# A change to a kernel

A Trainium2 kernel in raw Bass. Each change is traced through the code before it is run; then its result is given, and at the end why.

## The inputs

From the reference program:

~~~python
kernel_name = 'mk_macaron_d1_jaxref_r8_fc5962'
_drawn_inputs = setup_inputs
def setup_inputs(seed: int=0):
    np.random.seed(seed)
    _w = jnp.asarray
    def _L0_attn_setup():
        import jax, jax.numpy as jnp
        import numpy as np
        B, S, D, H = (2, 256, 128, 16)
        HD = D // H
        MAX_BIAS = 8.0
        def _alibi_bias(T, Sk, dtype):
            slopes = (2.0 ** (-MAX_BIAS / H)) ** jnp.arange(1, H + 1, dtype=dtype)
            qpos = jnp.arange(T)[:, None]
            kpos = jnp.arange(Sk)[None, :]
            rel = -jnp.abs(kpos - qpos).astype(dtype)
            return slopes[:, None, None] * rel[None]
        key = jax.random.key(seed)
        ks = jax.random.split(key, 5)
        sc = 1.0 / np.sqrt(D)
        return {'x': jax.random.normal(ks[0], (B, S, D), jnp.float32), 'Wq': jax.random.normal(ks[1], (D, D), jnp.float32) * sc, 'bq': jnp.zeros((D,), jnp.float32), 'Wk': jax.random.normal(ks[2], (D, D), jnp.float32) * sc, 'bk': jnp.zeros((D,), jnp.float32), 'Wv': jax.random.normal(ks[3], (D, D), jnp.float32) * sc, 'bv': jnp.zeros((D,), jnp.float32), 'Wo': jax.random.normal(ks[4], (D, D), jnp.float32) * sc, 'bo': jnp.zeros((D,), jnp.float32)}
    _L0_attn_in = _L0_attn_setup()
    def _L0_ffn_setup():
        import jax, jax.numpy as jnp
        import numpy as np
        B, T, D, E, TOP_K = (4, 512, 128, 8, 2)
        CAPACITY_FACTOR = 1.5
        key = jax.random.key(seed)
        k1, k2, k3 = jax.random.split(key, 3)
        x = jax.random.normal(k1, (B, T, D), dtype=jnp.float32)
        Wr = jax.random.normal(k2, (E, D), dtype=jnp.float32) * 0.02
        We = jax.random.normal(k3, (E, D, D), dtype=jnp.float32) * 0.02
        return {'x': x, 'Wr': Wr, 'We': We}
    _L0_ffn_in = _L0_ffn_setup()
    _d = {'L0_attn_x': _L0_attn_in['x'], 'L0_attn_Wq': _L0_attn_in['Wq'], 'L0_attn_bq': _L0_attn_in['bq'], 'L0_attn_Wk': _L0_attn_in['Wk'], 'L0_attn_bk': _L0_attn_in['bk'], 'L0_attn_Wv': _L0_attn_in['Wv'], 'L0_attn_bv': _L0_attn_in['bv'], 'L0_attn_Wo': _L0_attn_in['Wo'], 'L0_attn_bo': _L0_attn_in['bo'], 'L0_ffn_Wr': _L0_ffn_in['Wr'], 'L0_ffn_We': _L0_ffn_in['We']}
    _x0 = _d['L0_attn_x']
    _d['L0_attn_x'] = jax.random.normal(jax.random.fold_in(jax.random.key(seed), 1), (16, 512, 128), dtype=_x0.dtype)
    del _x0
    return _d
def setup_inputs(seed=0):
    import zlib
    import numpy as np
    out = dict(_drawn_inputs(seed))
    spreads = {'L0_attn_bq': (0.0, 0.333),
     'L0_attn_bk': (0.0, 0.8),
     'L0_attn_bv': (0.0, 0.1),
     'L0_attn_bo': (0.0, 0.1)}
    factors = {}
    for name, (base, spread) in spreads.items():
        noise = np.random.default_rng([zlib.crc32(name.encode()), seed]).standard_normal(out[name].shape)
        drawn = base * np.exp(spread * noise) if base else spread * noise
        out[name] = jnp.asarray(drawn.astype(out[name].dtype))
    for name, factor in factors.items():
        out[name] = (out[name] * factor).astype(out[name].dtype)
    return out
~~~

## The kernel

This version passes the check below. Parts that the changes do not touch are left out, as marked.

~~~python
from contextlib import ExitStack
import numpy as np
import concourse.bass as bass
from concourse import mybir
F32 = mybir.dt.float32
U32 = mybir.dt.uint32
BF16 = mybir.dt.bfloat16
ALU = mybir.AluOpType
ACT = mybir.ActivationFunctionType
AX = mybir.AxisListType
P = 128
NSEQ, S, D = 16, 512, 128
T = S // P
H, HD = 16, 8
E, TOP_K = 8, 2
# ... lines 16 to 31 left out
GROUPS = H // 4
VW = 32
VS = 16
# ... lines 35 to 42 left out
def after(b, n):
    return not isinstance(b, int) or b > n
class Consts:
    def __init__(self, nc, ctx):
# ... lines 47 to 50 left out
        before = (i[:, None] < i[None, :]).astype(np.float64)
# ... lines 52 to 64 left out
        self.ident = f[:, 0:P]
# ... lines 66 to 71 left out
        at = np.arange(S) % P
# ... lines 73 to 93 left out
def moe_layer(nc, tag, x, consts, Wr, We, x_in=None, out=None, ahead=None):
    with ExitStack() as ctx:
        def sb(name, shape, dt=F32):
            return ctx.enter_context(nc.sbuf_tensor(f"{tag}_{name}", shape, dt))
        def ps(name, shape):
            return ctx.enter_context(nc.psum_tensor(f"{tag}_{name}", shape, F32))
        def sem(name):
            return ctx.enter_context(nc.semaphore(f"{tag}_{name}"))
# ... lines 102 to 108 left out
        hn = sb("hn", [P, T, D])
        hT = [sb(f"hT{i}", [P, S]) for i in range(2)]
        L = sb("L", [P, T, E])
# ... lines 112 to 124 left out
        HE = E // 2
# ... lines 126 to 178 left out
        def _(sp):
            if x_in is not None:
                src = x_in.rearrange("b (t p) d -> p (b t) d", p=P)
                def load(b, u):
                    sp.dma_start(sequence(b), src[:, bass.ds(b * T, T), :]).then_inc(x_loaded[u], DMA)
                load(0, 0)
                for dst, c in consts.loads:
                    sp.dma_start(dst[:], c).then_inc(consts.placed, DMA)
                load(1, 1)
            sp.dma_start(we[:], We.rearrange("e d f -> d e f")).then_inc(w_in, DMA)
            with nc.allow_non_contiguous_dma(reason="the router's 1024 weights, once"):
                sp.dma_start(wrT[:], Wr.rearrange("e d -> d e")).then_inc(w_in, DMA)
            if x_in is not None:
                with sp.Fori(1, NSEQ // 2) as i:
                    for u in range(2):
                        sp.wait_ge(x_loaded[u], i * DMA)
# ... lines 195 to 197 left out
            if out is not None:
                dst = out.rearrange("b (t p) d -> p (b t) d", p=P)
                with sp.Fori(0, NSEQ - 1) as b:
                    sp.wait_ge(part_step, b * (3 * T) + (3 * T + 1))
                    sp.dma_start(dst[:, bass.ds(b * T, T), :], sequence(b)).then_inc(stored, DMA)
                sp.wait_ge(part_step, NSEQ * 3 * T)
                sp.dma_start(dst[:, (NSEQ - 1) * T:NSEQ * T, :], sequence(NSEQ - 1)).then_inc(stored, DMA)
                sp.wait_ge(stored, NSEQ * DMA)
        @block.tensor
        def _(pe):
            def turn_h(b, par):
# ... lines 209 to 211 left out
                for t in range(T):
                    mm = nc.tensor.transpose(hT_ps[:, t * P:(t + 1) * P], hn[:, t, :], consts.ident)
                mm.then_inc(hT_out, 1)
            def logits(b, par):
# ... lines 216 to 218 left out
                for t in range(T):
                    mm = nc.tensor.matmul(route_ps[:, 0, t, :], hT[par][:, t * P:(t + 1) * P], wrT[:],
                                          start=True, stop=True)
                mm.then_inc(logits_out, 1)
            def places(b):
                pe.wait_ge(route_step, b * RT + PICKED)
                nc.tensor.matmul(route_ps[:, 1, :, :], consts.before_b, picks[:], start=True, stop=False)
                for s in range(1, T):
                    mm = nc.tensor.matmul(route_ps[:, 1, s:T, :], consts.ones_b, picks[:, 0:T - s, :],
                                          start=False, stop=(s == T - 1))
                mm.then_inc(places_out, 1)
# ... lines 230 to 234 left out
            def experts_hi(b, par, t):
                if after(b, 0) or t >= 2:
                    pe.wait_ge(scaled_done, b * T + t - 1)
                nc.tensor.matmul(hi_ps[t % 2][:], hT[par][:, t * P:(t + 1) * P], we[:, HE:E, :],
                                 start=True, stop=True).then_inc(hi_out, 1)
            def step(b, par, half, this, next1, next2):
                if next1:
                    turn_h(b + 1, 1 - par)
                if this:
                    experts_lo(b, par, 0)
                    experts_hi(b, par, 0)
                if next1:
                    logits(b + 1, 1 - par)
                if this:
                    for t in (1, 2):
# ... lines 250 to 259 stand in the diff
        @block.scalar
        def _(act):
            def normalise(b, par):
                act.wait_ge(nmr_done, b + 1)
                if after(b, 0):
                    act.wait_ge(hT_out, b)
                for t in range(T):
                    ins = nc.scalar.activation(hn[:, t, :], xt(b, t), ACT.Identity,
                                               bias=nmr[:, t:t + 1], scale=rstd[:, t:t + 1])
                ins.then_inc(hn_done, 1)
            def copy_hT(b, par):
# ... lines 271 to 273 left out
                nc.scalar.activation(hT[par][:], hT_ps[:], ACT.Copy).then_inc(hT_copied, 1)
            def exp_gap(b):
                act.wait_ge(route_step, b * RT + GAP)
                nc.scalar.activation(egap[:], gap[:], ACT.Exp).then_inc(egap_done, 1)
            def scale_products(b, par, t):
# ... lines 279 to 283 left out
                for e in range(HE):
                    ins = nc.scalar.activation(scaled[t % 2][:, e, :], hi_ps[t % 2][:, e, :], ACT.Copy,
                                               scale=gates[par][:, t, HE + e:HE + e + 1])
# ... lines 287 to 305 left out
        def _(pool):
            def take_root(b):
# ... lines 308 to 310 left out
                nc.gpsimd.tensor_tensor(rstd[:], veps[:], consts.half_neg, ALU.pow).then_inc(rstd_done, 1)
            def sum_parts(b, t):
                n = b * T + t
                pool.wait_ge(scaled_done, n + 1)
                nc.gpsimd.tensor_tensor(part2[t % 2][:], scaled[t % 2][:, 0:2, :], scaled[t % 2][:, 2:4, :],
                                        ALU.add).then_inc(part_step, 1)
# ... lines 317 to 321 left out
                nc.gpsimd.tensor_tensor(part1[t % 2][:], part2[t % 2][:, 0, :], part2[t % 2][:, 1, :],
                                        ALU.add).then_inc(part_step, 1)
            def add_parts(b, t):
                pool.wait_ge(part_step, (b * T + t) * 3 + 2)
                pool.wait_ge(acc_step, added(b, t, HE - 1))
                nc.gpsimd.tensor_tensor(xt(b, t), xt(b, t), part1[t % 2][:], ALU.add).then_inc(part_step, 1)
# ... lines 328 to 333 left out
            pool.wait_ge(consts.placed, consts.N_PLACED)
# ... lines 335 to 340 left out
        def _(dve):
# ... lines 342 to 360 left out
            def shift_mean(b):
                dve.wait_ge(rstd_done, b + 1)
                nc.vector.scalar_tensor_tensor(out=nmr[:], in0=mean_var[:, :, 0], scalar=-1.0, in1=rstd[:],
                                               op0=ALU.mult, op1=ALU.mult).then_inc(nmr_done, 1)
# ... lines 365 to 367 left out
            def route(b, par, n):
                done = b * RT
                if n == 0:
                    dve.wait_ge(logits_out, b + 1)
                    nc.vector.tensor_copy(L[:], route_ps[:, 0]).then_inc(route_step, 1)
# ... lines 373 to 392 left out
                elif n == 4:
                    dve.wait_ge(route_step, done + 6)
                    nc.vector.tensor_tensor(picks[:], first[:], second[:], ALU.add).then_inc(route_step, 1)
                elif n == 5:
                    dve.wait_ge(egap_done, b + 1)
                    nc.vector.tensor_scalar(den[:], egap[:], 1.0, 2.0, ALU.add, ALU.mult).then_inc(route_step, 1)
                    nc.vector.tensor_tensor(g2[:], second[:], over_e(egap[:].unsqueeze(2)), ALU.mult).then_inc(
                        route_step, 1)
                elif n == 6:
                    dve.wait_ge(route_step, done + 9)
                    nc.vector.reciprocal(w1[:], den[:])
                    nc.vector.tensor_tensor(g12[:], g2[:], first[:], ALU.add).then_inc(route_step, 1)
                elif n == 7:
                    dve.wait_ge(route_step, done + 10)
                    nc.vector.tensor_tensor(gw[:], g12[:], over_e(w1[:].unsqueeze(2)), ALU.mult).then_inc(
                        route_step, 1)
                elif n == 8:
# ... lines 410 to 413 left out
                    nc.vector.scalar_tensor_tensor(out=gates[par][:], in0=route_ps[:, 1], scalar=float(CAP),
                                                   in1=gw[:], op0=ALU.is_lt, op1=ALU.mult).then_inc(
                        route_step, 1)
            def add_expert(b, par, t, e):
                if e > 0:
                    dve.wait_ge(acc_step, added(b, t, e - 1))
                nc.vector.scalar_tensor_tensor(out=xt(b, t), in0=lo_ps[t][:, e, :],
                                               scalar=gates[par][:, t, e:e + 1], in1=xt(b, t),
                                               op0=ALU.mult, op1=ALU.add).then_inc(acc_step, 1)
# ... lines 423 to 449 left out
            dve.wait_ge(consts.placed, consts.N_PLACED)
            statistics(0, 0, 0)
            aggregate(0)
            add_eps(0)
            shift_mean(0)
            all_steps(dve, step)
# ... lines 456 to 466 stand in the diff
             (2, 8): "normalise0", (2, 9): "normalise1", (2, 10): "normalise2", (3, 0): "normalise3"}
FINISH = {(3, 3): "add_output"}
PV_AFTER = {3: 0, 5: 1, 7: 2, 9: 3}
MAX_UNITS = 11
EXP_UNITS = 10
MASK_UNITS = 4
# ... lines 473 to 481 left out
class AttentionOperands:
    def __init__(self, nc, ctx, consts, Wq, bq, Wk, bk, Wv, bv, Wo, bo):
        def sb(name, shape, dt=F32):
            return ctx.enter_context(nc.sbuf_tensor(f"att_{name}", shape, dt))
        self.nc, self.consts = nc, consts
        self.w = {n: sb(n, [P, D]) for n in ("wq", "wk", "wv", "wo")}
        self.weights = list(zip(self.w.values(), (Wq, Wk, Wv, Wo)))
        self.bq_col, self.bk_col = sb("bq_col", [P, 1]), sb("bk_col", [P, 1])
        self.bv_col, self.bo_rows = sb("bv_col", [P, 1]), sb("bo_rows", [P, D])
# ... lines 491 to 498 left out
    def load(self, eng):
        for dst, src in self.weights:
            eng.dma_start(dst[:], src).then_inc(self.weights_in, DMA)
        bq, bk, bv, bo = self.biases
        eng.dma_start(self.bq_col[:], bq.rearrange("(p a) -> p a", a=1)).then_inc(self.weights_in, DMA)
        eng.dma_start(self.bk_col[:], bk.rearrange("(p a) -> p a", a=1)).then_inc(self.weights_in, DMA)
        eng.dma_start(self.bv_col[:], bv.rearrange("(p a) -> p a", a=1)).then_inc(self.weights_in, DMA)
        eng.dma_start(self.bo_rows[:], bo.partition_broadcast(P)).then_inc(self.weights_in, DMA)
        for i in range(2):
            for ab in range(2):
                r = ab * SIDE
                eng.dma_start(self.q_st[i][r + ALIBI_ROW:r + SIDE], self.consts.q_rows).then_inc(self.rows_in, DMA)
                eng.dma_start(self.k_st[i][r + ALIBI_ROW:r + SIDE], self.consts.k_rows[ab]).then_inc(self.rows_in, DMA)
# ... lines 512 to 519 left out
def attention(nc, x, consts, ops):
    scratch = nc.dram_tensor("qk_parts", [2, 2, len(Q_PARTS), 2, HD, PAIRS, S], BF16, kind="Internal").ap()
    w, q_st, k_st, v = ops.w, ops.q_st, ops.k_st, ops.v
    bq_col, bk_col, bv_col, bo_rows = ops.bq_col, ops.bk_col, ops.bv_col, ops.bo_rows
    with ExitStack() as ctx:
        def sb(name, shape, dt=F32):
            return ctx.enter_context(nc.sbuf_tensor(f"att_{name}", shape, dt))
        def ps(name, shape):
            return ctx.enter_context(nc.psum_tensor(f"att_{name}", shape, F32))
        def sem(name):
            return ctx.enter_context(nc.semaphore(f"att_{name}"))
# ... lines 531 to 536 left out
        hn = sb("hn", [P, T, D])
        hT = both(lambda i: sb(f"hT{i}", [P, S]))
        qk = both(lambda i: sb(f"qk{i}", [P, S]))
        rest = both(lambda i: sb(f"rest{i}", [P, S]))
        parts = both(lambda i: sb(f"parts{i}", [P, 3, S], BF16))
        neg_max = both(lambda i: sb(f"neg_max{i}", [P, 2, 2, PAIRS // 2, T], BF16))
        shift = sb("shift", [T * H // 2, P], BF16)
        probs = both(lambda i: sb(f"probs{i}", [P, EXP_UNITS, S]))
        oT = sb("oT", [P, S])
        rden = sb("rden", [P, T, PAIRS])
        bv_cols = sb("bv_cols", [P, P])
        out_bias = sb("out_bias", [P, D])
# ... lines 549 to 559 stand in the diff
        bn_done, stats_done, eps_added = sem("bn_done"), sem("stats_done"), sem("eps_added")
        rstd_done = sem("rstd_done")
        nmr_done = sem("nmr_done")
# ... lines 563 to 566 left out
        scratch_in = both(lambda i: both(lambda s: sem(f"scratch_in{i}{s}")))
        stack_in = both(lambda i: both(lambda hf: sem(f"stack_in{i}{hf}")))
        shift_in = both(lambda i: both(lambda hf: sem(f"shift_in{i}{hf}")))
# ... lines 570 to 603 stand in the diff
        def sequence(b):
            return x[:, bass.ds(b * (T * D), T * D)].rearrange("p (t d) -> p t d", d=D)
        def all_steps(eng, step):
            for b in range(-3, 2):
                step(b, b % 2, b // 2)
            with eng.Fori(1, NSEQ // 2 - 2) as i:
# ... lines 610 to 615 left out
        def walk(b, par, half, on_max=None, on_exp=None, on_pv=None, on_side=None, on_prepare=None):
            for g in range(GROUPS):
                for n in range(MAX_UNITS):
# ... lines 619 to 628 left out
                    if on_side and n in SIDE_WORK[g] and present(b, SIDE_WORK[g][n]):
                        on_side(b, par, half, SIDE_WORK[g][n])
                    if on_pv and n in PV_AFTER:
                        if g > 0 and there(b):
                            on_pv(b, par, g - 1, PV_AFTER[n])
                        if g == 0 and there(b - 1):
                            on_pv(b - 1, 1 - par, GROUPS - 1, PV_AFTER[n])
        def dve_splits(b, which):
            return isinstance(b, int) and b == 0 and which == "k"
# ... lines 638 to 644 stand in the diff
                ins = ops_of.tensor_scalar(parts[s][:, 0], qk[s][:], 1.0, 1.0, ALU.mult, ALU.mult)
            elif n == 1:
                eng.wait_ge(split_step[s], b * 4 + 1)
                ins = ops_of.tensor_tensor(rest[s][:], qk[s][:], parts[s][:, 0], ALU.subtract)
            elif n == 2:
                eng.wait_ge(split_step[s], b * 4 + 2)
                eng.sem_inc(passed, 1)
                ins = ops_of.tensor_scalar(parts[s][:, 1], rest[s][:], 1.0, 1.0, ALU.mult, ALU.mult)
            else:
                eng.wait_ge(split_step[s], b * 4 + 3)
# ... lines 655 to 657 left out
        def _(sp):
            def store_parts(b, par, half, side):
                for part, terms in enumerate(PART_TERMS[side]):
                    sp.wait_ge(split_step[side], b * 4 + (1, 3, 4)[part])
                    dst = scratch[par, side, terms].rearrange("t u d r s -> (u d r) t s")
                    sp.dma_start(dst, parts[side][:, part].unsqueeze(1).to_broadcast(list(dst.shape))).then_inc(
                        scratch_in[par][side], DMA)
# ... lines 665 to 671 stand in the diff
                    if hf == 0:
                        sp.wait_ge(scratch_in[par][side], half * (SCRATCH_DMAS * DMA) + SCRATCH_DMAS * DMA)
                    for ab in range(2):
# ... lines 675 to 681 stand in the diff
            def step(b, par, half):
                if there(b):
                    place_shift(b, par, half, 1)
# ... lines 685 to 691 left out
                    stack(b + 2, par, half + 1, 1)
            all_steps(sp, step)
        @block.tensor
# ... lines 695 to 736 stand in the diff
                    pe.wait_ge(masked, b * NK + (g + 1) * MASK_UNITS)
# ... lines 738 to 744 stand in the diff
                                          probs[g % 2][:, n, c:c + S - j * P], start=(ab == 0 and j == 0),
                                          stop=(ab == 1 and j == T - 1))
# ... lines 747 to 851 stand in the diff
                t = int(what[-1])
# ... lines 853 to 859 stand in the diff
                walk(b, par, half, None, exponentiate, copy_values, side, normalise)
            act.wait_ge(ops.weights_in, ops.N_WEIGHTS)
            nc.scalar.activation(bq_scaled[:], bq_col[:], ACT.Copy, scale=HD ** -0.5).then_inc(bias_scaled, 1)
            act.wait_ge(bias_scaled, 1)
            all_steps(act, step)
        @block.gpsimd
        def _(pool):
# ... lines 867 to 873 stand in the diff
                    views = [group[:, 8:10, 0:3:2, :].rearrange("p n a c -> p (n a) c")]
                else:
                    views = [group[:, n - 3:n + 1, a, :] for a in ((0,) if n == 3 else (0, 3))]
# ... lines 877 to 879 left out
            def prepare(b, par, half, what):
# ... lines 881 to 883 left out
                elif what == "take_root":
# ... lines 885 to 887 left out
                    nc.gpsimd.tensor_tensor(rstd[:], veps[:], consts.half_neg, ALU.pow).then_inc(rstd_done, 1)
                elif what == "add_bias":
                    pool.wait_ge(hn_done, b * T + T)
                    seq = sequence(b)
                    if not after(b, 0):
                        pool.wait_ge(bias_ready, 1)
# ... lines 894 to 900 stand in the diff
            def step(b, par, half):
                walk(b, par, half, on_exp=mask, on_prepare=prepare)
            pool.wait_ge(ops.weights_in, ops.N_WEIGHTS)
            all_steps(pool, step)
        @block.vector
# ... lines 906 to 917 stand in the diff
                elif what == "statistics":
                    if after(b, 0):
                        dve.wait_ge(nmr_done, b)
# ... lines 921 to 923 left out
                elif what == "aggregate":
# ... lines 925 to 929 left out
                elif what == "add_eps":
                    dve.wait_ge(stats_done, b + 1)
                    if after(b, 0):
                        dve.wait_ge(rstd_done, b)
                    nc.vector.tensor_scalar(veps[:], mean_var[:, :, 1], EPS, 0.0, ALU.add, ALU.add).then_inc(eps_added, 1)
                elif what == "shift_mean":
                    dve.wait_ge(rstd_done, b + 1)
# ... lines 937 to 959 stand in the diff
        x = ctx.enter_context(nc.sbuf_tensor("x", [P, NSEQ * T * D], F32))
        consts = Consts(nc, ctx)
        ops = AttentionOperands(nc, ctx, consts, Wq, bq, Wk, bk, Wv, bv, Wo, bo)
        moe_layer(nc, "moe1", x, consts, Wr, We, x_in=x_in, ahead=ops)
        attention(nc, x, consts, ops)
        moe_layer(nc, "moe2", x, consts, Wr, We, out=out)
_INS = ["L0_attn_x", "L0_attn_Wq", "L0_attn_bq", "L0_attn_Wk", "L0_attn_bk", "L0_attn_Wv", "L0_attn_bv",
        "L0_attn_Wo", "L0_attn_bo", "L0_ffn_Wr", "L0_ffn_We"]
def kernel(**inputs):
# ... lines 969 to 976 left out
    args = [nc.dram_tensor(n, list(a.shape), mybir.dt.from_np(a.dtype), kind="ExternalInput").ap()
            for n, a in arrays.items()]
    args.append(nc.dram_tensor("out", [NSEQ, S, D], F32, kind="ExternalOutput").ap())
# ... lines 980 to 982 left out
~~~

## The check

Each version is built for the chip and then run in the instruction-level simulator with its race detector on. The run must end, and the outputs must be finite and agree with the reference within bounds. A version can fail by a data race, a semaphore race, a deadlock, NaN or inf, wrong values, a read of memory that it has not written, or a refusal by the build. The simulator fills memory that was never written with NaN and refuses most reads of bytes that still belong to an earlier tile.

## Change 1, to the kernel above

~~~diff
--- before.py
+++ after.py
@@ -250,10 +250,9 @@
                         experts_lo(b, par, t)
                         experts_hi(b, par, t)
                     experts_lo(b, par, 3)
+                    experts_hi(b, par, 3)
                 if next1:
                     places(b + 1)
-                if this:
-                    experts_hi(b, par, 3)
             pe.wait_ge(consts.placed, consts.N_PLACED)
             pe.wait_ge(w_in, 2 * DMA)
             all_steps(pe, step)
@@ -456,11 +455,12 @@
             for e in (2, 3):
                 add_expert(NSEQ - 1, 1, T - 1, e)
 SIDE_WORK = [
-    {2: "project_q", 4: "shift_hi", 8: "project_k"},
-    {1: "turn_o1", 6: "project_v"},
-    {1: "turn_o", 6: "shift_lo", 10: "output"},
-    {1: "turn_o0", 8: "turn_h"},
+    {2: "project_q", 4: "shift_hi", 7: "project_k"},
+    {1: "turn_o1", 5: "project_v"},
+    {1: "turn_o", 5: "shift_lo", 9: "output"},
+    {1: "turn_o0", 7: "turn_h"},
 ]
+DVE_SIDE = ("turn_o0", "turn_o1")
 PREPARE = {(0, 5): "split_q0", (0, 6): "split_q1", (0, 7): "split_q2", (0, 8): "split_q3",
            (0, 10): "split_k0", (1, 0): "split_k1", (1, 1): "split_k2", (1, 2): "split_k3", (2, 5): "add_bias"}
 NORMALISE = {(2, 0): "statistics", (2, 1): "aggregate", (2, 2): "add_eps", (2, 3): "take_root", (2, 7): "shift_mean",
@@ -549,11 +549,10 @@
         o = sb("o", [P, T, D])
         o_fm = sb("o_fm", [P, S])
         y = sb("y", [P, T, D])
-        RING = 3
-        max_ps = [ps(f"max{i}", [P, S]) for i in range(RING)]
-        exp_ps = [ps(f"exp{i}", [P, S]) for i in range(RING)]
+        DVE_RING, ACT_RING = 4, 3
+        dve_ps = [ps(f"for_dve{i}", [P, S]) for i in range(DVE_RING)]
+        act_ps = [ps(f"for_act{i}", [P, S]) for i in range(ACT_RING)]
         pv_ps = ps("pv", [P, S])
-        side_ps = ps("side", [P, S])
         bias_scaled = sem("bias_scaled")
         bv_spread, bias_out, bias_ready = sem("bv_spread"), sem("bias_out"), sem("bias_ready")
         pool_passed, dve_passed = sem("pool_passed"), sem("dve_passed")
@@ -570,34 +569,53 @@
         SCRATCH_DMAS = 3
         STACK_DMAS = 5
         SHIFT_DMAS = 1
-        max_out = sem("max_out")
-        max_read = sem("max_read")
-        exp_out = sem("exp_out")
-        exp_done = sem("exp_done")
+        dve_out, dve_read = sem("dve_out"), sem("dve_read")
+        act_out, act_read = sem("act_out"), sem("act_read")
         masked = sem("masked")
         pv_out = sem("pv_out")
         pv_read = sem("pv_read")
-        turned = sem("turned")
-        side_read = sem("side_read")
         rden_done = sem("rden_done")
-        NM, NE, NK = GROUPS * MAX_UNITS, GROUPS * EXP_UNITS, GROUPS * MASK_UNITS
+        NK = GROUPS * MASK_UNITS
         HALVES = GROUPS // 2
-        order = [what for g in SIDE_WORK for what in g.values()]
+        dve_order, act_order = [], []
+        for g in range(GROUPS):
+            for n in range(MAX_UNITS):
+                dve_order.append((g, n))
+                if n < EXP_UNITS:
+                    act_order.append((g, n))
+                if n in SIDE_WORK[g]:
+                    (dve_order if SIDE_WORK[g][n] in DVE_SIDE else act_order).append(SIDE_WORK[g][n])
         def present(b, what):
             if not isinstance(b, int):
                 return True
             offset = {"turn_h": 3, "project_q": 2, "project_k": 2, "project_v": 1, "shift_lo": 1, "shift_hi": 0,
                       "turn_o1": -1, "turn_o": -1, "output": -1, "turn_o0": 0}[what]
             return 0 <= b + offset < NSEQ
-        L = len(order)
-        before = {-3: 0}
-        for n in range(-2, NSEQ + 2):
-            before[n] = before[n - 1] + sum(present(n - 1, what) for what in order)
-        def use(b, what):
-            here = order[:order.index(what) + 1]
+        def in_dve_ring(b, what):
+            return 0 <= b + 1 < NSEQ if isinstance(what, tuple) else present(b, what)
+        def in_act_ring(b, what):
+            return 0 <= b < NSEQ if isinstance(what, tuple) else present(b, what)
+        def counts(order, here):
+            before = {-3: 0}
+            for b in range(-2, NSEQ + 2):
+                before[b] = before[b - 1] + sum(here(b - 1, what) for what in order)
+            return before
+        dve_before, act_before = counts(dve_order, in_dve_ring), counts(act_order, in_act_ring)
+        assert 2 * len(dve_order) % DVE_RING == 0 and 2 * len(act_order) % ACT_RING == 0
+        def dve_unit(b, what):
+            ahead = dve_order[:dve_order.index(what)]
             if isinstance(b, int):
-                return before[b] + sum(present(b, w) for w in here)
-            return b * L + (before[2] - 2 * L + len(here))
+                return dve_before[b] + sum(in_dve_ring(b, w) for w in ahead)
+            return b * len(dve_order) + (dve_before[2] - 2 * len(dve_order) + len(ahead))
+        def act_unit(b, what):
+            ahead = act_order[:act_order.index(what)]
+            if isinstance(b, int):
+                return act_before[b] + sum(in_act_ring(b, w) for w in ahead)
+            return b * len(act_order) + (act_before[2] - 2 * len(act_order) + len(ahead))
+        def dve_bank(b, par, what):
+            return dve_ps[dve_unit(b if isinstance(b, int) else 2 + par, what) % DVE_RING]
+        def act_bank(b, par, what):
+            return act_ps[act_unit(b if isinstance(b, int) else 2 + par, what) % ACT_RING]
         block = ctx.enter_context(nc.Block())
         def xt(b, t):
             return x[:, bass.ds((b * T + t) * D, D)]
@@ -638,7 +656,7 @@
         def split(eng, ops_of, passed, b, par, half, what):
             s, n = int(what[-2] == "k"), int(what[-1])
             if n == 0:
-                eng.wait_ge(side_read, use(b - 2, "project_k" if s else "project_q"))
+                eng.wait_ge(act_read, act_unit(b - 2, "project_k" if s else "project_q") + 1)
                 if after(b, 0):
                     eng.wait_ge(scratch_in[1 - par][s], (half + par) * (SCRATCH_DMAS * DMA))
                 eng.sem_inc(passed, 1)
@@ -665,7 +683,7 @@
             def stack(b, par, half, hf):
                 pairs = slice(hf * PAIRS // 2, (hf + 1) * PAIRS // 2)
                 if after(b, 1):
-                    sp.wait_ge(exp_out, (b - 2) * NE + (hf + 1) * NE // 2)
+                    sp.wait_ge(act_out, act_unit(b - 2, (2 * hf + 1, EXP_UNITS - 1)) + 1)
                 sp.dma_start(q_st[par][SHIFT_ROW:SHIFT_ROW + SIDE + 1:SIDE, pairs, :],
                              consts.no_shift).then_inc(stack_in[par][hf], DMA)
                 for side, dst in enumerate((q_st[par], k_st[par])):
@@ -675,7 +693,7 @@
                         sp.dma_start(dst[ab * SIDE:ab * SIDE + HEAD_ROWS, pairs, :],
                                      scratch[par, side, :, ab, :, pairs]).then_inc(stack_in[par][hf], DMA)
             def place_shift(b, par, half, hf):
-                sp.wait_ge(side_read, use(b if hf else b - 1, "shift_hi" if hf else "shift_lo"))
+                sp.wait_ge(act_read, act_unit(b if hf else b - 1, "shift_hi" if hf else "shift_lo") + 1)
                 pairs = slice(hf * PAIRS // 2, (hf + 1) * PAIRS // 2)
                 sp.dma_start(q_st[par][SHIFT_ROW:SHIFT_ROW + SIDE + 1:SIDE, pairs, :],
                              shift[:]).then_inc(shift_in[par][hf], DMA)
@@ -695,42 +713,36 @@
         def _(pe):
             def take_max_scores(b, par, half, g, n):
                 i, heads = max_unit(n)
-                m = g * MAX_UNITS + n
+                unit, bank = dve_unit(b - 1, (g, n)), dve_bank(b - 1, 1 - par, (g, n))
                 if n == 0 and g in (0, 2):
                     pe.wait_ge(stack_in[par][g // 2], half * (STACK_DMAS * DMA) + STACK_DMAS * DMA)
-                if m >= RING:
-                    pe.wait_ge(max_read, b * NM + (m - RING + 1))
-                elif after(b, 0):
-                    last = max(k for k in range(NM) if k % RING == m % RING)
-                    pe.wait_ge(max_read, (b - 1) * NM + (last + 1))
+                if not isinstance(unit, int) or unit >= DVE_RING:
+                    pe.wait_ge(dve_read, unit - DVE_RING + 1)
                 width = (i + 1) * P
                 half_at, ab = g // 2, 1 - g % 2
                 for c, hh in enumerate(heads):
                     r, at, low = 4 * half_at + hh, c * width, ab * SIDE
                     if i > 0:
-                        nc.tensor.matmul(max_ps[m % RING][:, at:at + width - P],
+                        nc.tensor.matmul(bank[:, at:at + width - P],
                                          q_st[par][low:low + FAR_ROW, r, i * P:(i + 1) * P],
                                          k_st[par][low:low + FAR_ROW, r, 0:width - P], start=True, stop=True)
-                    mm = nc.tensor.matmul(max_ps[m % RING][:, at + width - P:at + width],
+                    mm = nc.tensor.matmul(bank[:, at + width - P:at + width],
                                           q_st[par][low:low + SIDE, r, i * P:(i + 1) * P],
                                           k_st[par][low:low + SIDE, r, width - P:width], start=True, stop=True)
-                mm.then_inc(max_out, 1)
+                mm.then_inc(dve_out, 1)
             def take_exp_scores(b, par, half, g, n):
-                m = g * EXP_UNITS + n
+                unit, bank = act_unit(b, (g, n)), act_bank(b, par, (g, n))
                 if n == 0 and g in (0, 2):
                     pe.wait_ge(shift_in[par][g // 2], half * (SHIFT_DMAS * DMA) + SHIFT_DMAS * DMA)
-                if m >= RING:
-                    pe.wait_ge(exp_done, b * NE + (m - RING + 1))
-                elif after(b, 0):
-                    last = max(k for k in range(NE) if k % RING == m % RING)
-                    pe.wait_ge(exp_done, (b - 1) * NE + (last + 1))
+                if not isinstance(unit, int) or unit >= ACT_RING:
+                    pe.wait_ge(act_read, unit - ACT_RING + 1)
                 low = (g % 2) * SIDE
                 for hh, j, c in exp_unit(n):
                     r = 4 * (g // 2) + hh
-                    mm = nc.tensor.matmul(exp_ps[m % RING][:, c:c + S - j * P],
+                    mm = nc.tensor.matmul(bank[:, c:c + S - j * P],
                                           k_st[par][low:low + FINE_ROW, r, j * P:(j + 1) * P],
                                           q_st[par][low:low + FINE_ROW, r, j * P:S], start=True, stop=True)
-                mm.then_inc(exp_out, 1)
+                mm.then_inc(act_out, 1)
             def weigh_values(b, par, g, j):
                 half_at, ab = divmod(g, 2)
                 if j == 0:
@@ -738,7 +750,7 @@
                     if ab == 0 and (g > 0 or after(b, 0)):
                         pe.wait_ge(pv_read, b * HALVES + half_at)
                     if g == 0:
-                        pe.wait_ge(side_read, use(b - 1, "project_v"))
+                        pe.wait_ge(act_read, act_unit(b - 1, "project_v") + 1)
                 for hh in range(4):
                     n, c = next((n, c) for n in range(EXP_UNITS) for h, jj, c in exp_unit(n) if (h, jj) == (hh, j))
                     mm = nc.tensor.matmul(pv_ps[VW * hh:VW * (hh + 1), j * P:S], v[par][:, j, 4 * half_at + hh, ab, :],
@@ -747,105 +759,111 @@
                 if j == T - 1:
                     mm.then_inc(pv_out, 1)
             def side(b, par, half, what):
-                n = use(b, what)
-                if not isinstance(n, int) or n > 1:
-                    pe.wait_ge(side_read, n - 1)
+                if what in DVE_SIDE:
+                    unit, bank = dve_unit(b, what), dve_bank(b, par, what)
+                    if not isinstance(unit, int) or unit >= DVE_RING:
+                        pe.wait_ge(dve_read, unit - DVE_RING + 1)
+                else:
+                    unit, bank = act_unit(b, what), act_bank(b, par, what)
+                    if not isinstance(unit, int) or unit >= ACT_RING:
+                        pe.wait_ge(act_read, unit - ACT_RING + 1)
                 if what == "turn_h":
                     pe.wait_ge(hn_done, (b + 3) * T + T)
                     for t in range(T):
-                        mm = nc.tensor.transpose(side_ps[:, t * P:(t + 1) * P], hn[:, t, :], consts.ident)
+                        mm = nc.tensor.transpose(bank[:, t * P:(t + 1) * P], hn[:, t, :], consts.ident)
                 elif what in ("project_q", "project_k"):
-                    mm = nc.tensor.matmul(side_ps[:], w["wq" if what == "project_q" else "wk"][:], hT[par][:],
+                    mm = nc.tensor.matmul(bank[:], w["wq" if what == "project_q" else "wk"][:], hT[par][:],
                                           start=True, stop=True)
                 elif what == "project_v":
                     for t in range(T):
-                        mm = nc.tensor.matmul(side_ps[:, t * P:(t + 1) * P], hT[1 - par][:, t * P:(t + 1) * P],
+                        mm = nc.tensor.matmul(bank[:, t * P:(t + 1) * P], hT[1 - par][:, t * P:(t + 1) * P],
                                               w["wv"][:], start=True, stop=True)
                 elif what in ("shift_lo", "shift_hi"):
                     hi = what == "shift_hi"
-                    pe.wait_ge(max_read, (b if hi else b + 1) * NM + (NM if hi else NM // 2))
-                    mm = nc.tensor.transpose(side_ps[0:T * H // 2, 0:P // 2].bitcast(BF16),
+                    pe.wait_ge(dve_read, dve_unit(b - 1 if hi else b, (3 if hi else 1, MAX_UNITS - 1)) + 1)
+                    mm = nc.tensor.transpose(bank[0:T * H // 2, 0:P // 2].bitcast(BF16),
                                              neg_max[par if hi else 1 - par][:, int(hi)], consts.ident_b)
                 elif what == "turn_o":
-                    pe.wait_ge(side_read, use(b, "turn_o1"))
+                    pe.wait_ge(dve_read, dve_unit(b, "turn_o1") + 1)
                     for t in range(T):
-                        mm = nc.tensor.transpose(side_ps[:, t * P:(t + 1) * P], o[:, t, :], consts.ident)
+                        mm = nc.tensor.transpose(bank[:, t * P:(t + 1) * P], o[:, t, :], consts.ident)
                 elif what == "output":
                     for t in range(T):
-                        mm = nc.tensor.matmul(side_ps[:, t * P:(t + 1) * P], o_fm[:, t * P:(t + 1) * P],
+                        mm = nc.tensor.matmul(bank[:, t * P:(t + 1) * P], o_fm[:, t * P:(t + 1) * P],
                                               w["wo"][:], start=True, stop=True)
                 else:
                     hf = int(what[-1])
                     pe.wait_ge(pv_read, (b - 1 if hf else b) * HALVES + (hf + 1))
                     for t in range(T):
-                        mm = nc.tensor.transpose(side_ps[:, t * P:(t + 1) * P], oT[:, t * P:(t + 1) * P], consts.ident)
-                mm.then_inc(turned, 1)
+                        mm = nc.tensor.transpose(bank[:, t * P:(t + 1) * P], oT[:, t * P:(t + 1) * P], consts.ident)
+                mm.then_inc(dve_out if what in DVE_SIDE else act_out, 1)
             def step(b, par, half):
                 walk(b, par, half, take_max_scores, take_exp_scores, weigh_values, side)
             pe.wait_ge(ops.weights_in, ops.N_WEIGHTS)
             pe.wait_ge(ops.rows_in, ops.N_ROWS)
             pe.wait_ge(ops.v_set, ops.N_V)
             pe.wait_ge(bv_spread, 1)
-            nc.tensor.matmul(side_ps[:, 0:D], bv_cols[:], w["wo"][:], start=True, stop=True).then_inc(bias_out, 1)
+            nc.tensor.matmul(dve_ps[0][:, 0:D], bv_cols[:], w["wo"][:], start=True, stop=True).then_inc(bias_out, 1)
             pe.wait_ge(bias_ready, 1)
             all_steps(pe, step)
         @block.scalar
         def _(act):
             def exponentiate(b, par, half, g, n):
-                m = g * EXP_UNITS + n
-                act.wait_ge(exp_out, b * NE + (m + 1))
+                act.wait_ge(act_out, act_unit(b, (g, n)) + 1)
                 if n == 0:
                     if g >= 2:
                         act.wait_ge(pv_out, b * GROUPS + (g - 1))
                     elif after(b, 0):
                         act.wait_ge(pv_out, (b - 1) * GROUPS + (g + 3))
-                nc.scalar.activation(probs[g % 2][:, n, :], exp_ps[m % RING][:], ACT.Exp).then_inc(exp_done, 1)
+                nc.scalar.activation(probs[g % 2][:, n, :], act_bank(b, par, (g, n))[:], ACT.Exp).then_inc(
+                    act_read, 1)
             def copy_values(b, par, g, j):
                 if j < T - 1 or g % 2 == 0:
                     return
                 hf = g // 2
                 act.wait_ge(pv_out, b * GROUPS + (g + 1))
                 if hf == 1:
-                    act.wait_ge(turned, use(b, "turn_o0"))
+                    act.wait_ge(dve_out, dve_unit(b, "turn_o0") + 1)
                 elif after(b, 0):
-                    act.wait_ge(turned, use(b, "turn_o1"))
+                    act.wait_ge(dve_out, dve_unit(b, "turn_o1") + 1)
                 nc.scalar.activation(oT[:], pv_ps[:], ACT.Copy).then_inc(pv_read, 1)
             def side(b, par, half, what):
-                if what in ("turn_o0", "turn_o1"):
+                if what in DVE_SIDE:
                     return
-                act.wait_ge(turned, use(b, what))
+                act.wait_ge(act_out, act_unit(b, what) + 1)
+                bank = act_bank(b, par, what)
                 if what == "project_v":
                     if after(b, 0):
                         act.wait_ge(pv_out, b * GROUPS)
                     nc.scalar.activation(
                         v[1 - par][:].rearrange("p t r s c -> p t r (s c)").rearrange(
                             "p t r (k c) -> p t r k c", c=VS)[:, :, :, 0:4:3, 0:HD],
-                        side_ps[:].rearrange("p (t r s c) -> p t r s c", t=T, s=2, c=HD),
-                        ACT.Copy).then_inc(side_read, 1)
+                        bank[:].rearrange("p (t r s c) -> p t r s c", t=T, s=2, c=HD),
+                        ACT.Copy).then_inc(act_read, 1)
                 elif what == "output":
                     if after(b, 1):
                         act.wait_ge(y_added, b - 1)
-                    nc.scalar.activation(y[:], side_ps[:].rearrange("p (t d) -> p t d", d=D),
-                                         ACT.Copy).then_inc(side_read, 1)
+                    nc.scalar.activation(y[:], bank[:].rearrange("p (t d) -> p t d", d=D),
+                                         ACT.Copy).then_inc(act_read, 1)
                 elif what == "turn_h":
-                    nc.scalar.activation(hT[1 - par][:], side_ps[:], ACT.Copy).then_inc(side_read, 1)
+                    nc.scalar.activation(hT[1 - par][:], bank[:], ACT.Copy).then_inc(act_read, 1)
                 elif what in ("project_q", "project_k"):
                     s = int(what == "project_k")
                     if after(b, -2):
                         act.wait_ge(split_step[s], (b + 1) * 4 + 4)
-                    nc.scalar.activation(qk[s][:], side_ps[:], ACT.Identity,
+                    nc.scalar.activation(qk[s][:], bank[:], ACT.Identity,
                                          bias=(bk_col if s else bq_scaled)[:],
-                                         scale=1.0 if s else HD ** -0.5).then_inc(side_read, 1)
+                                         scale=1.0 if s else HD ** -0.5).then_inc(act_read, 1)
                 elif what in ("shift_lo", "shift_hi"):
                     hi = what == "shift_hi"
                     if hi:
                         act.wait_ge(shift_in[par][0], (half + 1) * (SHIFT_DMAS * DMA))
                     elif after(b, -1):
                         act.wait_ge(shift_in[par][1], (half + 1) * (SHIFT_DMAS * DMA))
-                    nc.scalar.activation(shift[:], side_ps[0:T * H // 2, 0:P // 2].bitcast(BF16),
-                                         ACT.Copy).then_inc(side_read, 1)
+                    nc.scalar.activation(shift[:], bank[0:T * H // 2, 0:P // 2].bitcast(BF16),
+                                         ACT.Copy).then_inc(act_read, 1)
                 elif what == "turn_o":
-                    nc.scalar.activation(o_fm[:], side_ps[:], ACT.Copy).then_inc(side_read, 1)
+                    nc.scalar.activation(o_fm[:], bank[:], ACT.Copy).then_inc(act_read, 1)
             def normalise(b, par, half, what):
                 if what[:-1] != "normalise":
                     return
@@ -853,7 +871,7 @@
                 if t == 0:
                     act.wait_ge(nmr_done, b + 1)
                     if after(b, 0):
-                        act.wait_ge(turned, use(b - 4, "turn_h"))
+                        act.wait_ge(act_out, act_unit(b - 4, "turn_h") + 1)
                 nc.scalar.activation(hn[:, t, :], xt(b, t), ACT.Identity,
                                      bias=nmr[:, t:t + 1], scale=rstd[:, t:t + 1]).then_inc(hn_done, 1)
             def step(b, par, half):
@@ -867,7 +885,7 @@
             def mask(b, par, half, g, n):
                 if n not in (3, 7, EXP_UNITS - 1):
                     return
-                pool.wait_ge(exp_done, b * NE + (g * EXP_UNITS + n + 1))
+                pool.wait_ge(act_read, act_unit(b, (g, n)) + 1)
                 pool.sem_inc(pool_passed, 1)
                 group = probs[g % 2][:].rearrange("p n (a c) -> p n a c", c=P)
                 if n == EXP_UNITS - 1:
@@ -894,7 +912,7 @@
                     nc.gpsimd.tensor_tensor(seq, seq, out_bias[:].unsqueeze(1).to_broadcast([P, T, D]),
                                             ALU.add).then_inc(bias_added, 1)
                 elif what == "add_output":
-                    pool.wait_ge(side_read, use(b + 1, "output"))
+                    pool.wait_ge(act_read, act_unit(b + 1, "output") + 1)
                     pool.wait_ge(bias_added, b + 1)
                     seq = sequence(b)
                     nc.gpsimd.tensor_tensor(seq, seq, y[:], ALU.add).then_inc(y_added, 1)
@@ -906,12 +924,11 @@
         def _(dve):
             def find_max(b, par, half, g, n):
                 i, heads = max_unit(n)
-                m = g * MAX_UNITS + n
-                dve.wait_ge(max_out, b * NM + (m + 1))
+                dve.wait_ge(dve_out, dve_unit(b - 1, (g, n)) + 1)
                 width = (i + 1) * P
                 nc.vector.tensor_reduce(neg_max[par][:, g // 2, 1 - g % 2, heads[0]:heads[0] + len(heads), i],
-                                        max_ps[m % RING][:, 0:len(heads) * width].rearrange("p (r k) -> p r k", k=width),
-                                        AX.X, ALU.max, negate=True).then_inc(max_read, 1)
+                                        dve_bank(b - 1, 1 - par, (g, n))[:, 0:len(heads) * width].rearrange("p (r k) -> p r k", k=width),
+                                        AX.X, ALU.max, negate=True).then_inc(dve_read, 1)
             def statistics(b, par, half, what):
                 if what[:-2] == "split_" and dve_splits(b, what[-2]):
                     split(dve, nc.vector, dve_passed, b, par, half, what)
@@ -937,23 +954,23 @@
                     nc.vector.scalar_tensor_tensor(out=nmr[:], in0=mean_var[:, :, 0], scalar=-1.0, in1=rstd[:],
                                                    op0=ALU.mult, op1=ALU.mult).then_inc(nmr_done, 1)
             def side(b, par, half, what):
-                if what in ("turn_o0", "turn_o1"):
+                if what in DVE_SIDE:
                     hf = int(what[-1])
                     c = b - 1 if hf else b
-                    dve.wait_ge(turned, use(b, what))
-                    heads = side_ps[:].rearrange("p (t h c) -> p t h c", t=T, c=VS)
+                    dve.wait_ge(dve_out, dve_unit(b, what) + 1)
+                    heads = dve_bank(b, par, what)[:].rearrange("p (t h c) -> p t h c", t=T, c=VS)
                     nc.vector.reciprocal(rden[:].unsqueeze(3), heads[:, :, :, HD:HD + 1]).then_inc(rden_done, 1)
                     dve.wait_ge(rden_done, c * HALVES + (hf + 1))
                     nc.vector.tensor_tensor(o[:, :, hf * PAIRS * HD:(hf + 1) * PAIRS * HD].rearrange("p t (h c) -> p t h c", c=HD),
                                             heads[:, :, :, 0:HD], rden[:].unsqueeze(3).to_broadcast([P, T, PAIRS, HD]),
-                                            ALU.mult).then_inc(side_read, 1)
+                                            ALU.mult).then_inc(dve_read, 1)
             def step(b, par, half):
                 walk(b, par, half, find_max, None, None, side, statistics)
             dve.wait_ge(ops.weights_in, ops.N_WEIGHTS)
             dve.wait_ge(ops.v_set, ops.N_V)
             nc.vector.tensor_copy(bv_cols[:], bv_col[:].to_broadcast([P, P])).then_inc(bv_spread, 1)
             dve.wait_ge(bias_out, 1)
-            nc.vector.tensor_tensor(out_bias[:], side_ps[:, 0:D], bo_rows[:], ALU.add).then_inc(bias_ready, 1)
+            nc.vector.tensor_tensor(out_bias[:], dve_ps[0][:, 0:D], bo_rows[:], ALU.add).then_inc(bias_ready, 1)
             all_steps(dve, step)
 def macaron(nc, x_in, Wq, bq, Wk, bk, Wv, bv, Wo, bo, Wr, We, out):
     with ExitStack() as ctx:
~~~

### Trace

1. The diff, hunk by hunk.
- MoE `step` on PE: `experts_hi(b, par, 3)` moves ahead of `places(b + 1)`; it touches `hi_ps[1]`, `hi_out` and `places_out`.
- `SIDE_WORK`: five side units move one slot earlier; `DVE_SIDE` names turn_o0 and turn_o1.
- PSUM: `max_ps` 3, `exp_ps` 3, `pv`, `side` become `dve_ps` 4, `act_ps` 3, `pv`.
- Semaphores: max/exp/side pairs become `dve_out`/`dve_read` and `act_out`/`act_read`, numbered by `dve_unit` and `act_unit`.
- `split`, `stack`, `place_shift`, `add_output`, `mask`, `normalise`: waits are renamed to the new counts.
- PE `take_max_scores`, `take_exp_scores`, `weigh_values`, `side`: banks and waits come from the rings.
- ACT and DVE consumers: they read `act_bank` and `dve_bank` and increment `act_read` and `dve_read`.
- Bias start: `dve_ps[0]` replaces `side_ps`.

2. MoE hunk. `experts_hi` waits `scaled_done >= b*T + 2` for t=3, which ACT raises from earlier hi products. `places` waits `route_step` and writes `route_ps`. Could the new order make a cycle? The scaling of tile 1 needs hi products 0 and 1 of sequence b, already issued, and gates of b, whose places were issued one step earlier. Nothing printed makes it need `places(b+1)`, so the move closes here; some of ACT's MoE lines are left out.

3. PSUM size. Each `[P, S]` fp32 tensor is 512*4 = 2048 bytes, one bank. The old total is 3+3+1+1 = 8 and the new total is 4+3+1 = 8, exactly the eight banks that the Trainium skill's PSUM page gives.

4. Ring arithmetic. `dve_order` has 4*11 + 2 = 46 entries; 92 % 4 = 0. `act_order` has 4*10 + 8 = 48; 96 % 3 = 0. Both asserts hold, and a bank chosen with `2 + par` is constant over the loop of two steps. In the loop b runs over 2..11. Step 1 is also full: max unit of sequence 2, exp of 1, turn_o1, turn_o and output of sequence 0, turn_h of 4. So the linear formula also holds for the references to step b-1, such as `act_unit(b - 1, "project_v")`.

5. Middle step, DVE ring. Unit u waits `dve_read >= u - 3`, so unit u-4, the last holder of the bank, has been read. DVE increments once per unit, on the `tensor_tensor` for turn_o and on the reduce for max, in the order of `dve_order`. The reciprocal reads the bank earlier on the same engine and the multiply waits `rden_done`, so the release covers both reads. Bank reuse is ordered.

6. ACT ring, bank reuse. Unit u waits `act_read >= u - 2`, so unit u-3 was read. The bank is free. Banks are not the only thing the old wait protected, however. The removed lines are:
`n = use(b, what)` and `if not isinstance(n, int) or n > 1: pe.wait_ge(side_read, n - 1)`.
With a single side bank, that wait meant that every earlier side unit had been copied out by ACT or DVE. Which PE reads relied on that? project_q, project_k and project_v read `hT`, written by ACT from turn_h. output reads `o_fm`, written by ACT from turn_o.

7. Middle step for those readers. turn_o sits at (2,1) and output at (2,9). Between them come exp units (2,2) to (2,9) and shift_lo, nine units, so output is turn_o + 10, and `act_read >= u - 2` covers turn_o's copy. turn_h at (3,7) of step b-1 is followed by exp (3,8), (3,9), then (0,0), (0,1), (0,2), then project_q: six units later. That also covers it. In the steady state the distance exceeds three.

8. First trips. `in_act_ring` gives exp units only for 0 <= b < 16. Step -3 holds only turn_h of sequence 0 (offset 3), so `act_before[-3] = 0` and turn_h is unit 0. Step -2 holds project_q (-2+2 = 0), project_k and turn_h of sequence 1; project_v, shift_lo and shift_hi are absent. So `act_before[-2] = 1`: project_q is unit 1, project_k unit 2, turn_h unit 3.

9. PE for project_q in step -2. The condition is `if not isinstance(unit, int) or unit >= ACT_RING`. Here unit = 1 is an int and 1 < 3, so no wait is issued. The branch then issues `nc.tensor.matmul(bank[:], w["wq"...][:], hT[par][:], ...)` with no wait of its own. Here par = 0, so it reads `hT[0]`.

10. Who writes `hT[0]`? In step -3 par = -3 % 2 = 1, and ACT runs `nc.scalar.activation(hT[1 - par][:], bank[:], ACT.Copy).then_inc(act_read, 1)`, which is `hT[0]`. ACT starts that only after `act_out >= 1`, raised by PE's turn_h. PE's next side instruction is project_q. Could another PE wait fall between? Max units need b+1 >= 0, exp units need b >= 0, and `on_pv` needs `there`, so steps -3 and -2 have no scores or values before it. The pre-loop waits are on weights, rows, v and bias, none on this copy. The question stays open in the kernel: the read of `hT[0]` is unordered with its write. Old code: project_q was use 2 and waited `side_read >= 1`.

11. project_k at unit 2 has the same hole. turn_h at unit 3 waits only `act_read >= 1`. In step -1, project_q follows turn_h directly as unit 4 and waits `act_read >= 2`, while turn_h's copy is the fourth read; `hT[1]` is raced too.

12. Last trip. In step 16 no exp unit remains, and turn_o and output are the only ACT units, adjacent: u and u+1. output waits `act_read >= u - 1`, while the copy into `o_fm` makes it u+1. That is another race, on `o_fm`.

13. Deadlock is not reached through these places: the ring waits name earlier units only, and PE, ACT and DVE walk one order.

14. Weighing. The first fault met is the unordered read of `hT[0]` by project_q in step -2 against ACT's copy, present on every schedule because no semaphore links them. The matmul can also read stale or never-written bytes, and wrong numbers could follow, but the missing order itself is what a race detector should flag first. The forecast is a data race.

Verdict before the run: it fails with a data race (chance of passing: 3 in 100).

### Result

The version failed with a data race.

~~~text
RaceCondition: Single-core race (core 0)
WRITE(att_hT0) without proper synchronization with prior op READ(att_hT0) which is PE instruction #327, but this WRITE is only synchronized with PE instructions through #325.
Prior Instruction I-2198 :  PE Matmult out=[dt.float32@att_for_act2_set:[[512, 128], [1, 512]]] in=[dt.float32@att_hT0_set:[[512, 128], [1, 512]], dt.float32@att_wk_set:[[128, 128], [1, 128]]] start_tensor_calc=True stop_tensor_calc=True tile_size=(128, 128) tile_position=(0, 0)  update:S[att_act_out]++1
Current Instruction I-5696 : ACT Activation wait:S[att_act_out]>=1 out=[dt.float32@att_hT0_set:[[512, 128], [1, 512]]] in=[dt.float32@att_for_act0_set:[[512, 128], [1, 512]], 0, 1, 0] func=ActivationFunctionType.Copy  update:S[att_act_read]++1
~~~

## Trying a fix

Steps 9-11 found it: PE #327 (I-2198, att_wk into att_for_act2) is project_k, unit 2; ACT I-5696, waiting att_act_out>=1, is turn_h's copy into att_hT0. Add PE waits for turn_h's and, per step 12, turn_o's copies. DVE's rden reuse lost the same protection in step 15.

~~~diff
--- before.py
+++ after.py
@@ -773,4 +773,5 @@
                         mm = nc.tensor.transpose(bank[:, t * P:(t + 1) * P], hn[:, t, :], consts.ident)
                 elif what in ("project_q", "project_k"):
+                    pe.wait_ge(act_read, act_unit(b - 1, "turn_h") + 1)
                     mm = nc.tensor.matmul(bank[:], w["wq" if what == "project_q" else "wk"][:], hT[par][:],
                                           start=True, stop=True)
@@ -789,4 +790,5 @@
                         mm = nc.tensor.transpose(bank[:, t * P:(t + 1) * P], o[:, t, :], consts.ident)
                 elif what == "output":
+                    pe.wait_ge(act_read, act_unit(b, "turn_o") + 1)
                     for t in range(T):
                         mm = nc.tensor.matmul(bank[:, t * P:(t + 1) * P], o_fm[:, t * P:(t + 1) * P],
@@ -959,4 +961,5 @@
                     c = b - 1 if hf else b
                     dve.wait_ge(dve_out, dve_unit(b, what) + 1)
+                    dve.wait_ge(dve_read, dve_unit(b, what))
                     heads = dve_bank(b, par, what)[:].rearrange("p (t h c) -> p t h c", t=T, c=VS)
                     nc.vector.reciprocal(rden[:].unsqueeze(3), heads[:, :, :, HD:HD + 1]).then_inc(rden_done, 1)
~~~

The projection waits now name turn_h of step b-1. project_v reads the hT that project_q of the previous step already waited for. The output wait covers o_fm, and the DVE wait orders rden's reuse. Each wait names an earlier unit whose consumer needs nothing later from PE, so no cycle is expected; no memory or semaphore is added. A second fault in the moved side slots or the MoE hunk remains the main risk. Chance of passing: 86 in 100.

The patched version passed the check.

The run confirms that the patched version passes the simulator's check; it was not run on a chip. The patch cures the fault. Its `o_fm` and `rden` waits were not tested alone, and project_k's wait repeats project_q's. "in step 15" is false for `rden`: turn_o's wait already covers that step's turn_o0, and the gap is turn_o1 in step 16. In the other steps the DVE self-wait adds an order behind the preceding max reduction that `rden` does not need.

## Why change 1 failed

The deciding rule is that a ring wait covers only the units at least one ring depth back; a buffer written by the consumer of a nearer unit needs its own order. Before the change, `pe.wait_ge(side_read, n - 1)` made PE wait until every earlier side unit had been read, so the single side bank also protected `hT`.

The rule comes from the code and the message. The Trainium skill's overview says engines run in parallel and are ordered only by semaphores, so a chip would be harmed: the projections could read unwritten or stale `hT`.

The trace in hindsight. Steps 8 to 11 decided it, and their unit numbers recount correctly. One clause is too narrow: step 11 says that turn_h at unit 3 waits only `act_read >= 1`, but its branch also has `pe.wait_ge(hn_done, (b + 3) * T + T)`. That wait comes after both projections, so it leaves their reads uncovered and the verdict stands. Step 12's second fault also recounts, and the patched version closes it with `act_unit(b, "turn_o") + 1`; that race alone was not run. Step 6 looked only at PE readers. DVE's `rden` lost its old cover too, in step 16, where turn_o1 directly follows turn_o0 of step 15; the patched version adds a DVE wait there, and whether that overlap would be flagged was not run. The patched version settles step 2's reordering for the checker; it rested partly on left-out lines.

To carry over. When a single shared bank becomes a ring, list each buffer that the old full-drain wait also ordered, and recount the new distance in the first and last trips, where units missing from the sequence bring producer and consumer closer together than the ring depth.
